# A change to a kernel

A Trainium2 kernel in raw Bass. Each change is traced through the code before it is run; then its result is given, and at the end why.

## The inputs

From the reference program:

~~~python
kernel_name = 'mk_dlrm_tower_d1_rec_r8_4e91fe'
~~~

The reference program's inputs, by name, type and shape:

~~~text
dense_ctx: float32 [512, 16]
ids: int32 [512, 39]
tbl_0: float32 [125000, 16]
tbl_1: float32 [1250, 16]
tbl_2: float32 [1000, 16]
tbl_3: float32 [1000, 16]
tbl_4: float32 [1250, 16]
tbl_5: float32 [12500, 16]
tbl_6: float32 [12500, 16]
tbl_7: float32 [1250, 16]
tbl_8: float32 [1000, 16]
tbl_9: float32 [1250, 16]
tbl_10: float32 [1000, 16]
tbl_11: float32 [1000, 16]
tbl_12: float32 [1000, 16]
tbl_13: float32 [12500, 16]
tbl_14: float32 [12500, 16]
tbl_15: float32 [1000, 16]
tbl_16: float32 [1000, 16]
tbl_17: float32 [1250, 16]
tbl_18: float32 [12500, 16]
tbl_19: float32 [125000, 16]
tbl_20: float32 [1250, 16]
tbl_21: float32 [1250, 16]
tbl_22: float32 [12500, 16]
tbl_23: float32 [12500, 16]
tbl_24: float32 [125000, 16]
tbl_25: float32 [1000, 16]
tbl_26: float32 [1000, 16]
tbl_27: float32 [1250, 16]
tbl_28: float32 [12500, 16]
tbl_29: float32 [125000, 16]
tbl_30: float32 [1250, 16]
tbl_31: float32 [1250, 16]
tbl_32: float32 [12500, 16]
tbl_33: float32 [125000, 16]
tbl_34: float32 [125000, 16]
tbl_35: float32 [12500, 16]
tbl_36: float32 [125000, 16]
tbl_37: float32 [125000, 16]
tbl_38: float32 [1000, 16]
W_top1: float32 [400, 512]
b_top1: float32 [512]
W_top2: float32 [512, 256]
b_top2: float32 [256]
W_top3: float32 [256, 1]
L0_rec_w0: float32 [1521, 128]
L0_rec_w1: float32 [4992, 128]
L0_rec_w2: float32 [4992, 128]
L0_rec_b0: float32 [128]
L0_rec_b1: float32 [128]
L0_rec_b2: float32 [128]
~~~

## The kernel

This version passes the check below. Parts that the changes do not touch are left out, as marked.

~~~python
from contextlib import ExitStack
import concourse.bass as bass
from concourse import mybir
ALU = mybir.AluOpType
ACT = mybir.ActivationFunctionType
F32 = mybir.dt.float32
I32 = mybir.dt.int32
AX_X = mybir.AxisListType.X
P = 128
BATCH = 512
FIELDS = 39
EMB = 16
UNITS = 128
LAYERS = 3
TILE_B = 32
TILES = BATCH // TILE_B
N = TILE_B * EMB
H = N // 2
GROUP = P // TILE_B
GROUPS = -(-FIELDS // GROUP)
LAST_GROUP = FIELDS - GROUP * (GROUPS - 1)
SHIFTS = FIELDS // 2 + 1
PER_STEP = 3
STEPS0 = -(-SHIFTS // PER_STEP)
SHIFT_OF = [[k + STEPS0 * j for j in range(PER_STEP) if k + STEPS0 * j < SHIFTS] for k in range(STEPS0)]
WIDE = PER_STEP * FIELDS
NARROW = len(SHIFT_OF[-1]) * FIELDS
XT_ROWS = FIELDS + SHIFTS - 1
LOADS0 = [(0, 2), (2, 4), (4, 6), (6, 7)]
PAIR_GROUPS = 3
PAIRS = GROUP * PAIR_GROUPS
PLAIN_IN = [3, 3, 0, 0, 3, 0, 0, 3, 0, 0, 3]
def chunks():
    out, field, p = [], 2 * PAIRS, 0
    for n in PLAIN_IN:
        out.append(("D", field, n) if n else ("P", p, 4))
        field, p = field + n, p + (not n)
    return out
CHUNKS = chunks()
NCH = len(CHUNKS)
XB_ROW = [sum(n for _, _, n in CHUNKS[:c]) for c in range(NCH + 1)]
FIRST_P = PLAIN_IN.index(0)
LAST_P = NCH - 1 - PLAIN_IN[::-1].index(0)
NP = PAIRS // 2
STEPS = 2 * NCH
RING = 14
RING_AT = [0, 3, 6, 10, 0, 3, 7, 11, 0, 4, 8, 11, 0, 3, 7, 11, 0, 4, 8, 0, 4, 10]
def ring_back(s):
    n = CHUNKS[s % NCH][2]
    for d in range(1, STEPS + 1):
        r = (s - d) % STEPS
        if RING_AT[r] < RING_AT[s] + n and RING_AT[s] < RING_AT[r] + CHUNKS[r % NCH][2]:
            return d
RING_BACK = [ring_back(s) for s in range(STEPS)]
SUM_SLOTS = 2
QUADS = [q for q in ((0, PAIRS // GROUP, GROUP), (PAIRS // GROUP, 1, PAIRS % GROUP)) if q[2]]
LEFT, RIGHT = slice(0, UNITS // 2), slice(UNITS // 2, UNITS)
N1, N2 = slice(0, H), slice(H, N)
TOP1, TOP2 = 512, 256
DENSE = 16
DENSE_AT = 32
def pair_fields(p):
    q, j = p // 2, 2 * (p % 2)
    return [(2 * GROUP * q + j + r, 2 * GROUP * q + GROUP + j + r) for r in range(2)]
def build(nc, ids_in, base_in, masks_in, table, xt, xq, dense_t, w0a, w0b, w1, w2, b0, b1, b2,
          wt1, bt1, wt2, bt2, wt3, out):
    ctx = ExitStack()
    with ctx:
        def sb(name, shape, dt=F32):
            return ctx.enter_context(nc.sbuf_tensor(name, shape, dt))
        def pb(name):
            return ctx.enter_context(nc.psum_tensor(name, [P, N], F32))
        def sem(name):
            return ctx.enter_context(nc.semaphore(name))
# ... lines 75 to 83 left out
        xb = sb("xb", [P, FIELDS, N])
        z = sb("z", [P, RING, N])
        sums = sb("sums", [P, SUM_SLOTS, 3, 2, H])
# ... lines 87 to 110 left out
        acc0 = pb("acc0")
        acc = [None, pb("acc1"), pb("acc2")]
        mix_ps = pb("mix_ps")
        p7_ps = pb("p7_ps")
        t_ps = [pb("t0_ps"), pb("t1_ps")]
        nrm_ps = pb("nrm_ps")
        nrm, root, prod, half, dsum = (
            nrm_ps[:, r * LAYERS * TILE_B:(r + 1) * LAYERS * TILE_B].rearrange("p (k b) -> p k b", k=LAYERS)
            for r in range(5))
        dsum_alone = t_ps[1][:, 0:LAYERS * TILE_B].rearrange("p (k b) -> p k b", k=LAYERS)
        h1_ps = [acc0, acc[1], mix_ps, p7_ps]
        ids_loaded, masks_loaded = sem("ids_loaded"), sem("masks_loaded")
        rows_ready, rows_seen = sem("rows_ready"), sem("rows_seen")
        rows_gathered, last_gathered = sem("rows_gathered"), sem("last_gathered")
        mixed_step, mixed_ready = sem("mixed_step"), sem("mixed_ready")
        xt_written, xq_written = sem("xt_written"), sem("xq_written")
        w0a_loaded, w0b_loaded = sem("w0a_loaded"), sem("w0b_loaded")
        w_loaded = [None, sem("w1_loaded"), sem("w2_loaded")]
        bias_loaded, small_loaded = sem("bias_loaded"), sem("small_loaded")
        w0_ready = sem("w0_ready")
        s_step = [None, sem("s1_step"), sem("s2_step")]
        ones_ready, pads_ready = sem("ones_ready"), sem("pads_ready")
        x3_loaded, x3_copied = sem("x3_loaded"), sem("x3_copied")
        xr_loaded = [sem(f"xr_loaded{g}") for g in range(len(LOADS0))]
        xb_loaded = [sem(f"xb_loaded{c}") for c in range(NCH)]
        z0_ready = sem("z0_ready")
        z_ready, z_used = sem("z_ready"), sem("z_used")
        sums_ready = sem("sums_ready")
        acc0_ready = sem("acc0_ready")
        cross_ready, p1_ready, u2_ready = sem("cross_ready"), sem("p1_ready"), sem("u2_ready")
        v_step, v_used = sem("v_step"), sem("v_used")
        scaled_ready = sem("scaled_ready")
        t1_ready, t0_ready = sem("t1_ready"), sem("t0_ready")
        sq_ready = [sem(f"sq_ready{k}") for k in range(LAYERS)]
        raw_ready = [sem("raw_ready0"), None, sem("raw_ready2")]
        ssum_ready = [sem(f"ssum_ready{k}") for k in range(LAYERS)]
        dsum_ready = sem("dsum_ready")
# ... lines 148 to 150 left out
        h1_acc, h1_ready = sem("h1_acc"), sem("h1_ready")
        h2_acc, h2_ready = sem("h2_acc"), sem("h2_ready")
        y_acc, y_ready, y_written = sem("y_acc"), sem("y_ready"), sem("y_written")
        def at_first(i):
            return isinstance(i, int) and i == 0
        def chunks_to(i, k, c):
            return STEPS * i + (k - 1) * NCH + c + 1
        def mix_no(i, k):
            return 2 * i + k - 1
        def layers_of(first=False, last=False):
            return (1 if last else 0), (2 if first else 3)
        def load_x(engine, i):
            blk = xt[bass.ds(i, 1), :, :].rearrange("a m n -> (a m) n")
            src = bass.AP(blk.tensor, blk.offset, [[0, PER_STEP], [N, FIELDS], [1, N]])
            engine.dma_start(x3[:, :], src).then_inc(x3_loaded, 16)
        def load_shifted(engine, i, g):
            k0, k1 = LOADS0[g]
            shifts = len(SHIFT_OF[k1 - 1])
            blk = xt[bass.ds(i, 1), :, :].rearrange("a m n -> (a m) n")
            src = bass.AP(blk.tensor, blk.offset + k0 * N, [[STEPS0 * N, shifts], [N, FIELDS], [1, (k1 - k0) * N]])
            engine.dma_start(xr[0:shifts * FIELDS, k0:k1, :].rearrange("p k n -> p (k n)"),
                             src).then_inc(xr_loaded[g], 16)
        block = ctx.enter_context(nc.Block())
        @block.gpsimd
        def _(pool):
            nc.gpsimd.memset(ones[:, :], 1.0).then_inc(ones_ready, 1)
            pool.wait_ge(ids_loaded, 32)
            def gather(i, groups):
                if groups[0] == 0:
                    if not at_first(i):
                        pool.wait_ge(xt_written, 64 * i)
                        pool.wait_ge(mixed_ready, i)
                    nc.gpsimd.tensor_tensor(rows_of[:, :], ids_sb[:, bass.ts(i, GROUPS)], base_sb[:, :],
                                            ALU.add).then_inc(rows_ready, 1)
                    pool.wait_ge(rows_ready, i + 1)
                    pool.sem_inc(rows_seen, 1)
                for g in groups:
                    n = P if g < GROUPS - 1 else LAST_GROUP * TILE_B
                    nc.gpsimd.indirect_dma_start(
                        gathered[0:n, g, :], None, table[:, :],
                        bass.IndirectOffsetOnAxis(rows_of[0:n, g:g + 1], 0)
                        ).then_inc(rows_gathered if g < GROUPS - 1 else last_gathered, 16)
            def over_row(x):
                return x.rearrange("p (a b) -> p a b", a=1).broadcast_to([P, PAIR_GROUPS, EMB])
            def mix_rows(i):
                both = gathered[:, 0:2 * PAIR_GROUPS, :].rearrange("p (q s) d -> p q s d", s=2)
                pool.wait_ge(rows_gathered, 16 * (GROUPS - 1) * (i + 1))
                if at_first(i):
                    pool.wait_ge(masks_loaded, 16)
                else:
                    pool.wait_ge(xq_written, 16 * i)
                nc.gpsimd.tensor_tensor(masked[:, :, :], both[:, :, 1, :], over_row(masks[:, 1:2]),
                                        ALU.mult).then_inc(mixed_step, 1)
                nc.gpsimd.tensor_tensor(mixed[:, :, :], both[:, :, 0, :], over_row(masks[:, 0:1]),
                                        ALU.mult).then_inc(mixed_step, 1)
                pool.wait_ge(mixed_step, 2 * i + 2)
                nc.gpsimd.tensor_tensor(mixed[:, :, :], mixed[:, :, :], masked[:, :, :],
                                        ALU.add).then_inc(mixed_ready, 1)
            def pair_sums(i, k, c):
                p = CHUNKS[c][1]
                at = RING_AT[(k - 1) * NCH + c]
                n = (k - 1) * NP + p
                b11, t3 = z[:, at:at + 2, N1], z[:, at:at + 2, N2]
                b2 = z[:, at + 2:at + 4, :].rearrange("p r (h n) -> p h r n", h=2)
                t2, t41 = sums[:, n % SUM_SLOTS, 0, :, :], sums[:, n % SUM_SLOTS, 1:3, :, :]
                pool.wait_ge(z_ready, chunks_to(i, k, c))
                before = [(kk, cc) for kk in (1, 2) for cc in range(NCH) if CHUNKS[cc][0] == "P"]
                kk, cc = before[(n - SUM_SLOTS) % len(before)]
                if n >= SUM_SLOTS:
                    pool.wait_ge(z_used, chunks_to(i, kk, cc))
                elif not at_first(i):
                    pool.wait_ge(z_used, chunks_to(i - 1, kk, cc))
                done = 2 * (2 * NP * i + n)
                nc.gpsimd.tensor_tensor(t2, t3, b11, ALU.add).then_inc(sums_ready, 1)
                pool.wait_ge(sums_ready, done + 1)
                t2_twice = t2.rearrange("p (a r) n -> p a r n", a=1).broadcast_to([P, 2, 2, H])
                nc.gpsimd.tensor_tensor(t41, b2, t2_twice, ALU.subtract).then_inc(sums_ready, 1)
            def tile(i, mix=True, gathers=True, last=False):
                for k in (1, 2):
                    for c in range(NCH):
                        if CHUNKS[c][0] == "D":
                            continue
                        pair_sums(i, k, c)
                        if k == 1 and c == FIRST_P and mix:
                            mix_rows(i + 1)
                        if k == 1 and c == LAST_P and gathers:
                            gather(i + 2, range(0, 5))
                        if k == 2 and c == LAST_P and gathers:
                            gather(i + 2, range(5, GROUPS))
                        if k == 2 and c == FIRST_P + 1 and last:
                            nc.gpsimd.memset(xb[:, 3:5, :], 0.0).then_inc(pads_ready, 1)
            gather(0, range(GROUPS))
            mix_rows(0)
            gather(1, range(GROUPS))
            tile(0)
            with pool.Fori(1, TILES - 2) as i:
                tile(i)
            tile(TILES - 2, gathers=False)
            tile(TILES - 1, mix=False, gathers=False, last=True)
        @block.sync
        def _(sp):
# ... lines 252 to 257 left out
            def write_rows(i):
                def write(first, g0, g1, fields=GROUP):
                    blk = xt[bass.ds(i, 1), first:first + (g1 - g0 - 1) * GROUP + fields, :].rearrange(
                        "a (g f) (b d) -> (a f b) g d", f=fields, d=EMB)
                    sp.dma_start(blk, gathered[0:fields * TILE_B, g0:g1, :]).then_inc(xt_written, 16)
                full, rest = divmod(SHIFTS - 1, GROUP)
                sp.wait_ge(rows_gathered, 16 * (GROUPS - 1) * (i + 1))
                write(0, 0, GROUPS - 1)
                write(FIELDS, 0, full)
                write(FIELDS + full * GROUP, full, full + 1, rest)
                sp.wait_ge(last_gathered, 16 * (i + 1))
                write((GROUPS - 1) * GROUP, GROUPS - 1, GROUPS, LAST_GROUP)
            def write_mixed(i):
                sp.wait_ge(mixed_ready, i + 1)
                blk = xq[bass.ds(i, 1), :, :].rearrange("a m n -> (a m) n")
                sp.dma_start(blk.rearrange("(q f) (b d) -> (f b) q d", f=GROUP, d=EMB),
                             mixed[:, :, :]).then_inc(xq_written, 16)
            def load_layer0(i):
                load_x(sp, i)
                for g in range(len(LOADS0)):
                    load_shifted(sp, i, g)
            def load_rows(c, blk, first, rows, at):
                src = blk[first:first + rows, :].rearrange("m n -> (m n)")
                sp.dma_start(xb[:, at:at + rows, :].rearrange("p m n -> p (m n)"),
                             bass.AP(src.tensor, src.offset, [[0, P], [1, rows * N]])).then_inc(xb_loaded[c], 16)
            def load_chunk(i, c):
                t, d, rows = CHUNKS[c]
                plain = xt[bass.ds(i, 1), :, :].rearrange("a m n -> (a m) n")
                mix = xq[bass.ds(i, 1), :, :].rearrange("a m n -> (a m) n")
                if t == "D":
                    load_rows(c, plain, d, rows, XB_ROW[c])
                else:
                    load_rows(c, mix, 2 * d, 2, XB_ROW[c])
                    load_rows(c, plain, pair_fields(d)[0][1], 2, XB_ROW[c] + 2)
# ... lines 292 to 305 left out
            def load_fields(i):
                sp.wait_ge(xq_written, 16 * (i + 1))
                for c in range(NCH):
                    sp.wait_ge(z_ready, chunks_to(i - 1, 2, c))
                    load_chunk(i, c)
            with sp.Fori(1, TILES - 1) as i:
                load_fields(i)
                write_rows(i + 1)
                write_mixed(i + 1)
                sp.wait_ge(xt_written, 64 * (i + 2))
                sp.wait_ge(acc0_ready, i + 1)
                load_layer0(i + 1)
            load_fields(TILES - 1)
            sp.wait_ge(z_ready, chunks_to(TILES - 1, 2, 0))
            sp.dma_start(wt1_sb, wt1[0:LAYERS * P, :].rearrange("(k p) o -> p k o", p=P)
                         ).then_inc(small_loaded, 16)
            sp.wait_ge(z_ready, chunks_to(TILES - 1, 2, 2))
            sp.dma_start(wt2_sb, wt2.rearrange("(k p) o -> p k o", p=P)).then_inc(small_loaded, 16)
            sp.wait_ge(pads_ready, 1)
            for j in range(TOP1 // P):
                r = slice(j * DENSE_AT, j * DENSE_AT + DENSE)
                sp.dma_start(wt1d_sb[r, :], wt1[LAYERS * P:LAYERS * P + DENSE, j * P:(j + 1) * P]
                             ).then_inc(small_loaded, 16)
                sp.dma_start(dense_sb[r, :], dense_t).then_inc(small_loaded, 16)
            sp.wait_ge(y_ready, 1)
            sp.dma_start(out.rearrange("b a -> a b"), y_sb).then_inc(y_written, 16)
            sp.wait_ge(y_written, 16)
        @block.scalar
        def _(act):
# ... lines 335 to 349 left out
            def evacuate0(i):
                act.wait_ge(acc0_ready, i + 1)
                if not at_first(i):
                    act.wait_ge(t0_ready, i)
                    act.wait_ge(feat_ready, i)
                nc.scalar.activation(sq[:, 0, :], acc0[:, :], ACT.Square, bias=bias[:, 0:1]).then_inc(sq_ready[0], 1)
                nc.scalar.activation(traw0[:, :], acc0[:, :], ACT.Identity,
                                     bias=bias[:, 0:1]).then_inc(raw_ready[0], 1)
            def copy_x(i):
                act.wait_ge(x3_loaded, 16 * (i + 1))
                if isinstance(i, int) and i == 1:
                    act.wait_ge(feat_ready, 1)
                else:
                    act.wait_ge(z_ready, STEPS * (i - 1))
                nc.scalar.copy(t_ps[1][0:WIDE, :], x3[:, :]).then_inc(x3_copied, 1)
            def carry(i, k):
                n = mix_no(i, k)
                act.wait_ge(z_used, chunks_to(i, k, LAST_P))
                if not (at_first(i) and k == 1):
                    act.wait_ge(v_step, 5 * n)
                    act.wait_ge(v_used, n)
                nc.scalar.copy(cross[RIGHT, N2], mix_ps[LEFT, N2]).then_inc(cross_ready, 1)
                nc.scalar.copy(p7_ps[RIGHT, N2], mix_ps[LEFT, N1]).then_inc(cross_ready, 1)
                act.wait_ge(v_step, 5 * n + 2)
                nc.scalar.copy(cross[LEFT, N1], cross[RIGHT, N2]).then_inc(u2_ready, 1)
                nc.scalar.copy(v[LEFT, N1], mix_ps[RIGHT, N1]).then_inc(p1_ready, 1)
            def evacuate1(i, last=False):
                act.wait_ge(v_used, mix_no(i, 1) + 1)
                if not last:
                    act.wait_ge(z0_ready, len(LOADS0) * (i + 2))
                nc.scalar.copy(t_ps[1][:, :], raw12[:, :]).then_inc(t1_ready, 1)
                if not at_first(i):
                    act.wait_ge(ssum_ready[2], i)
                nc.scalar.activation(sq[:, 1, :], raw12[:, :], ACT.Square).then_inc(sq_ready[1], 1)
            def evacuate2(i):
                act.wait_ge(scaled_ready, i + 1)
                act.wait_ge(ssum_ready[1], i + 1)
                nc.scalar.activation(sq[:, 1, :], raw12[:, :], ACT.Square, bias=bias[:, 2:3]).then_inc(sq_ready[2], 1)
                nc.scalar.activation(raw12[:, :], raw12[:, :], ACT.Identity,
                                     bias=bias[:, 2:3]).then_inc(raw_ready[2], 1)
            def square_root(event, k0, k1):
                act.wait_ge(nrm_ready, event + 1)
                nc.scalar.activation(root[:, k0:k1, :], nrm[:, k0:k1, :], ACT.Sqrt).then_inc(root_ready, 1)
            def tile(i, first=False, last=False):
                if not first:
                    carry(i - 1, 2)
                    evacuate2(i - 1)
                if not last:
                    copy_x(i + 1)
                carry(i, 1)
                evacuate1(i, last)
                if not last:
                    evacuate0(i + 1)
                square_root(i + 1, *layers_of(first, last))
            evacuate0(0)
            square_root(0, 0, 1)
            tile(0, first=True)
            with act.Fori(1, TILES - 1) as i:
                tile(i)
            tile(TILES - 1, last=True)
            carry(TILES - 1, 2)
            evacuate2(TILES - 1)
            square_root(TILES + 1, 2, 3)
# ... lines 413 to 421 left out
            act.wait_ge(y_acc, 1)
            nc.scalar.copy(y_sb, nrm_ps[0:1, :]).then_inc(y_ready, 1)
        @block.vector
        def _(dve):
            def over_d(x):
                return x.rearrange("p (b a) -> p b a", a=1).broadcast_to([P, TILE_B, EMB])
            def by_sample(x):
                return x.rearrange("p (b d) -> p b d", d=EMB)
            def mixed_weights(k, part):
                for q, groups, count in QUADS:
                    rows = w_sb[k][:, 2 * GROUP * q:2 * GROUP * (q + groups), :].rearrange(
                        "p (q s j) o -> p q s j o", s=2, j=GROUP)
                    a11, a21 = rows[:, :, 0, 0:count, LEFT], rows[:, :, 0, 0:count, RIGHT]
                    a12, a22 = rows[:, :, 1, 0:count, LEFT], rows[:, :, 1, 0:count, RIGHT]
                    mine = slice(GROUP * q, GROUP * q + groups * count)
                    s1, s2, s4 = (s_sb[k][:, r, mine, :].rearrange("p (q j) o -> p q j o", j=count) for r in range(3))
                    if part:
                        dve.wait_ge(s_step[k], part * len(QUADS))
                    else:
                        dve.wait_ge(w_loaded[k], 16)
                    out_, x, y, op = [(s1, a21, a22, ALU.add), (s2, s1, a11, ALU.subtract),
                                      (s4, a12, s2, ALU.subtract), (a21, a11, a21, ALU.subtract)][part]
                    nc.vector.tensor_tensor(out_, x, y, op).then_inc(s_step[k], 1)
            def products0(i, groups):
                if at_first(i):
                    dve.wait_ge(x3_loaded, 16)
                    x = x3[:, :]
                else:
                    dve.wait_ge(x3_copied, i)
                    x = t_ps[1][0:WIDE, :]
                for g in groups:
                    k0, k1 = LOADS0[g]
                    n = WIDE if k1 < STEPS0 else NARROW
                    dve.wait_ge(xr_loaded[g], 16 * (i + 1))
                    nc.vector.tensor_tensor(
                        xr[0:n, k0:k1, :],
                        x[0:n, :].rearrange("p (a n) -> p a n", a=1).broadcast_to([n, k1 - k0, N]),
                        xr[0:n, k0:k1, :], ALU.mult).then_inc(z0_ready, 1)
            def products(i, k, c):
                s = (k - 1) * NCH + c
                (kind, _, n), at = CHUNKS[c], RING_AT[s]
                if c == 0:
                    dve.wait_ge(t0_ready if k == 1 else t1_ready, i + 1)
                if k == 1:
                    dve.wait_ge(xb_loaded[c], (16 if kind == "D" else 32) * (i + 1))
                back = RING_BACK[s]
                if back <= s:
                    dve.wait_ge(z_used, STEPS * i + s - back + 1)
                elif not at_first(i):
                    dve.wait_ge(z_used, STEPS * (i - 1) + s - back + 1 + STEPS)
                nc.vector.tensor_tensor(
                    z[:, at:at + n, :],
                    t_ps[k - 1][:, :].rearrange("p (a n) -> p a n", a=1).broadcast_to([P, n, N]),
                    xb[:, XB_ROW[c]:XB_ROW[c] + n, :], ALU.mult).then_inc(z_ready, 1)
            def shared_sums(i, k):
                n = mix_no(i, k)
                dve.wait_ge(cross_ready, 2 * n + 1)
                nc.vector.tensor_tensor(cross[RIGHT, N2], cross[RIGHT, N2], mix_ps[RIGHT, N1],
                                        ALU.add).then_inc(v_step, 1)
                dve.wait_ge(v_step, 5 * n + 1)
                nc.vector.tensor_tensor(cross[RIGHT, N2], cross[RIGHT, N2], mix_ps[RIGHT, N2],
                                        ALU.add).then_inc(v_step, 1)
                dve.wait_ge(v_step, 5 * n + 2)
                dve.wait_ge(cross_ready, 2 * n + 2)
                nc.vector.tensor_tensor(v[RIGHT, N1], cross[RIGHT, N2], p7_ps[RIGHT, N1], ALU.add).then_inc(v_step, 1)
                dve.wait_ge(v_step, 5 * n + 3)
                nc.vector.tensor_tensor(v[RIGHT, N2], v[RIGHT, N1], p7_ps[RIGHT, N2], ALU.add).then_inc(v_step, 1)
                dve.wait_ge(u2_ready, n + 1)
                nc.vector.tensor_tensor(v[LEFT, N2], cross[LEFT, N1], mix_ps[LEFT, N1], ALU.add).then_inc(v_step, 1)
            def add_shared(i, k):
                n = mix_no(i, k)
                dve.wait_ge(z_used, chunks_to(i, k, NCH - 1))
                dve.wait_ge(v_step, 5 * n + 5)
                dve.wait_ge(p1_ready, n + 1)
                if k == 1:
                    nc.vector.scalar_tensor_tensor(raw12[:, :], acc[1][:, :], bias[:, 1:2], v[:, :],
                                                   ALU.add, ALU.add).then_inc(v_used, 1)
                else:
                    nc.vector.tensor_tensor(acc[2][:, :], acc[2][:, :], v[:, :], ALU.add).then_inc(v_used, 1)
                    dve.wait_ge(v_used, n + 1)
                    nc.vector.tensor_tensor(by_sample(raw12[:, :]), by_sample(acc[2][:, :]),
                                            over_d(rnorm[:, 1, :]), ALU.mult).then_inc(scaled_ready, 1)
            def sum_squares(k, i):
                dve.wait_ge(sq_ready[k], i + 1)
                nc.vector.tensor_reduce(ssum[:, k, :], by_sample(sq[:, min(k, 1), :]),
                                        axis=AX_X, op=ALU.add).then_inc(ssum_ready[k], 1)
            def sum_d(k, i, into=dsum):
                if k != 1:
                    dve.wait_ge(raw_ready[k], i + 1)
                nc.vector.tensor_reduce(into[:, k, :], by_sample((traw0 if k == 0 else raw12)[:, :]),
                                        axis=AX_X, op=ALU.add).then_inc(dsum_ready, 1)
            def norm_sums(k, i):
                sum_d(k, i)
                sum_squares(k, i)
            def normalize(event, k0, k1, dsum=dsum):
                if k0 == 0:
                    dve.wait_ge(dsum_ready, 1 if at_first(event) else 3 * event)
                else:
                    dve.wait_ge(dsum_ready, LAYERS * TILES - (2 - k0))
                dve.wait_ge(root_ready, event + 1)
                nc.vector.reciprocal(inv[:, k0:k1, :], root[:, k0:k1, :]).then_inc(norm_step, 1)
                dve.wait_ge(norm_step, 4 * event + 1)
                nc.vector.tensor_tensor(prod[:, k0:k1, :], nrm[:, k0:k1, :], inv[:, k0:k1, :],
                                        ALU.mult).then_inc(norm_step, 1)
                dve.wait_ge(norm_step, 4 * event + 2)
                nc.vector.scalar_tensor_tensor(half[:, k0:k1, :], prod[:, k0:k1, :], -0.5, inv[:, k0:k1, :],
                                               ALU.mult, ALU.mult).then_inc(norm_step, 1)
                dve.wait_ge(norm_step, 4 * event + 3)
                nc.vector.scalar_tensor_tensor(rnorm[:, k0:k1, :], half[:, k0:k1, :], 1.5, inv[:, k0:k1, :],
                                               ALU.add, ALU.mult).then_inc(norm_step, 1)
                dve.wait_ge(norm_step, 4 * event + 4)
                cols = feat[:, bass.ds(event, 1), :, :].rearrange("p a k b -> p (a k) b")
                nc.vector.tensor_tensor(cols[:, k0:k1, :], dsum[:, k0:k1, :], rnorm[:, k0:k1, :],
                                        ALU.mult).then_inc(feat_ready, 1)
            def scale0(i):
                nc.vector.scalar_tensor_tensor(by_sample(t_ps[0][:, :]), by_sample(acc0[:, :]), bias[:, 0:1],
                                               over_d(rnorm[:, 0, :]), ALU.add, ALU.mult).then_inc(t0_ready, 1)
            def tile(i, first=False, last=False):
                for c in range(NCH):
                    products(i, 1, c)
                    if c == 2 and not first:
                        shared_sums(i - 1, 2)
                    if c == 5 and not first:
                        add_shared(i - 1, 2)
                    if c == 6 and not first:
                        norm_sums(2, i - 1)
                    if c >= NCH - 4 and first:
                        mixed_weights(2, c - NCH + 4)
                    if c == 8 and not last:
                        products0(i + 1, (0,))
                    if c == 10 and not last:
                        products0(i + 1, (1, 2, 3,))
                shared_sums(i, 1)
                add_shared(i, 1)
                for c in range(NCH):
                    products(i, 2, c)
                    if c == 4:
                        norm_sums(1, i)
                    if c == 6 and not last:
                        norm_sums(0, i + 1)
                    if c == 10:
                        normalize(i + 1, *layers_of(first, last))
                        if not last:
                            scale0(i + 1)
            dve.wait_ge(w0a_loaded, 16)
            dve.wait_ge(w0b_loaded, 16)
            nc.vector.tensor_tensor(w0_sb[:, :, :], w0_sb[:, :, :], w0m, ALU.add).then_inc(w0_ready, 1)
            for part in range(4):
                mixed_weights(1, part)
            products0(0, range(len(LOADS0)))
# ... lines 572 to 585 left out
        def _(pe):
            def layer0(i):
                if not at_first(i):
                    pe.wait_ge(raw_ready[0], i)
                    pe.wait_ge(t0_ready, i)
                for g, (k0, k1) in enumerate(LOADS0):
                    pe.wait_ge(z0_ready, len(LOADS0) * i + g + 1)
                    for k in range(k0, k1):
                        n = WIDE if k < STEPS0 - 1 else NARROW
                        for o in (LEFT, RIGHT):
                            last = nc.tensor.matmul(acc0[o, :], w0_sb[0:n, k, o], xr[0:n, k, :],
                                                    start=(k == 0), stop=(k == STEPS0 - 1))
                last.then_inc(acc0_ready, 1)
            def direct(i, k, c):
                _, field, n = CHUNKS[c]
                at = RING_AT[(k - 1) * NCH + c]
                for r in range(n):
                    for o in (LEFT, RIGHT):
                        last = nc.tensor.matmul(acc[k][o, :], w_sb[k][:, field + r, o], z[:, at + r, :],
                                                start=(c == 0 and r == 0), stop=(c == NCH - 1 and r == n - 1),
                                                skip_group_check=True)
                last.then_inc(z_used, 1)
            def pairs(i, k, c):
                p = CHUNKS[c][1]
# ... lines 610 to 613 left out
                def block(bank, side, cols, weights, moving, start=False, stop=False):
                    return nc.tensor.matmul(bank[side, cols], weights, moving, start=start, stop=stop,
                                            skip_group_check=True)
                for r, (a, b) in enumerate(pair_fields(p)):
                    s4 = s_sb[k][:, 2, 2 * p + r, :]
                    block(acc[k], LEFT, N1, w_sb[k][:, b, LEFT], z[:, at + 2 + r, N1])
                    block(mix_ps, RIGHT, N1, w_sb[k][:, a, LEFT], z[:, at + r, N1], first and r == 0, final and r == 1)
                    block(acc[k], LEFT, N2, s4, z[:, at + 2 + r, N2])
                    block(p7_ps, RIGHT, N1, w_sb[k][:, a, RIGHT], z[:, at + r, N2], first and r == 0, final and r == 1)
                done = 2 * (2 * NP * i + n)
                pe.wait_ge(sums_ready, done + 1)
                block(mix_ps, LEFT, N2, s_sb[k][:, 1, 2 * p, :], sums[:, slot, 0, 0, :], first, final)
                block(mix_ps, RIGHT, N2, s_sb[k][:, 1, 2 * p + 1, :], sums[:, slot, 0, 1, :], False, final)
                pe.wait_ge(sums_ready, done + 2)
                for r, (a, b) in enumerate(pair_fields(p)):
                    block(mix_ps, LEFT, N1, s_sb[k][:, 0, 2 * p + r, :], sums[:, slot, 2, r, :], False, final and r == 1)
                    last = block(acc[k], RIGHT, N1, w_sb[k][:, b, RIGHT], sums[:, slot, 1, r, :])
                last.then_inc(z_used, 1)
            def layer(i, k, chunks, first=False):
                for c in chunks:
                    if c == 0 and not at_first(i):
                        if k == 1:
                            pe.wait_ge(v_used, mix_no(i - 1, 1) + 1)
                        else:
                            pe.wait_ge(scaled_ready, i)
                    if first and c == 0:
                        pe.wait_ge(s_step[k], 4 * len(QUADS))
                    if c == FIRST_P and not (at_first(i) and k == 1):
                        pe.wait_ge(v_step, 5 * mix_no(i, k))
                        pe.wait_ge(p1_ready, mix_no(i, k))
                    pe.wait_ge(z_ready, chunks_to(i, k, c))
                    if CHUNKS[c][0] == "D":
                        direct(i, k, c)
                    else:
                        pairs(i, k, c)
            def add_partitions(event, k0, k1):
                for k in range(k0, k1):
                    pe.wait_ge(ssum_ready[k], event - k + 1)
                if not at_first(event):
                    pe.wait_ge(feat_ready, event)
                for o in (LEFT, RIGHT):
                    last = nc.tensor.matmul(nrm_ps[o, k0 * TILE_B:k1 * TILE_B], ones[:, :],
                                            ssum[:, k0:k1, :].rearrange("p k b -> p (k b)"),
                                            start=True, stop=True)
                last.then_inc(nrm_ready, 1)
            def tile(i, first=False, last=False):
                layer(i, 1, range(NCH), first)
                if not last:
                    layer0(i + 1)
                layer(i, 2, range(0, 7), first)
                add_partitions(i + 1, *layers_of(first, last))
                layer(i, 2, range(7, NCH), first)
            pe.wait_ge(w0_ready, 1)
            pe.wait_ge(ones_ready, 1)
            layer0(0)
            add_partitions(0, 0, 1)
            tile(0, first=True)
            with pe.Fori(1, TILES - 1) as i:
                tile(i)
            tile(TILES - 1, last=True)
            pe.wait_ge(small_loaded, 13 * 16)
            pe.wait_ge(feat_ready, TILES + 1)
            pe.wait_ge(raw_ready[0], TILES)
            pe.wait_ge(v_used, mix_no(TILES - 1, 1) + 1)
            for j in range(TOP1 // P):
                o = slice(j * P, (j + 1) * P)
                if j == 2:
                    pe.wait_ge(v_step, 5 * mix_no(TILES, 1))
                    pe.wait_ge(p1_ready, mix_no(TILES, 1))
                    add_partitions(TILES + 1, 2, 3)
                for k in range(LAYERS - 1):
                    nc.tensor.matmul(h1_ps[j][:, :], wt1_sb[:, k, o], feat[:, k:k + TILES, k, :],
                                     start=(k == 0), stop=False)
            for j in range(TOP1 // P):
                r = slice(j * DENSE_AT, (j + 1) * DENSE_AT)
                nc.tensor.matmul(h1_ps[j][:, :], wt1d_sb[r, :], dense_sb[r, :], start=False, stop=False)
            pe.wait_ge(feat_ready, TILES + 2)
            for j in range(TOP1 // P):
                o = slice(j * P, (j + 1) * P)
                nc.tensor.matmul(h1_ps[j][:, :], wt1_sb[:, LAYERS - 1, o], feat[:, LAYERS - 1:LAYERS - 1 + TILES, LAYERS - 1, :],
                                 start=False, stop=True).then_inc(h1_acc, 1)
            for k in range(TOP1 // P):
                pe.wait_ge(h1_ready, k + 1)
                for j in range(TOP2 // P):
                    last = nc.tensor.matmul(t_ps[j][:, :], wt2_sb[:, k, j * P:(j + 1) * P], h1[:, k, :],
# ... lines 699 to 701 left out
            for k in range(TOP2 // P):
                pe.wait_ge(h2_ready, k + 1)
                last = nc.tensor.matmul(nrm_ps[0:1, :], wt3_sb[:, k:k + 1], h2[:, k, :],
                                        start=(k == 0), stop=(k == TOP2 // P - 1))
            last.then_inc(y_acc, 1)
def kernel(**inputs):
# ... lines 708 to 733 left out
        "dense_t": np.ascontiguousarray(a["dense_ctx"].T), "w0a": w0a, "w0b": w0b,
        "w1": a["L0_rec_w1"], "w2": a["L0_rec_w2"], "b0": a["L0_rec_b0"], "b1": a["L0_rec_b1"],
        "b2": a["L0_rec_b2"], "wt1": a["W_top1"], "bt1": a["b_top1"], "wt2": a["W_top2"], "bt2": a["b_top2"],
        "wt3": a["W_top3"],
    }
    nc = bacc.Bacc("TRN2", target_bir_lowering=False, num_devices=1, dynamic_dma_scratch_size=4096)
    t = {n: nc.dram_tensor(f"in_{n}", v.shape, mb.dt.from_np(v.dtype), kind="ExternalInput").ap()
         for n, v in ins.items()}
    xt = nc.dram_tensor("xt", [TILES, XT_ROWS, N], mb.dt.float32, kind="Internal").ap()
    xq = nc.dram_tensor("xq", [TILES, PAIRS, N], mb.dt.float32, kind="Internal").ap()
    out = nc.dram_tensor("out_y", [BATCH, 1], mb.dt.float32, kind="ExternalOutput").ap()
    build(nc, t["ids"], t["base"], t["masks"], t["table"], xt, xq, t["dense_t"], t["w0a"], t["w0b"], t["w1"], t["w2"],
          t["b0"], t["b1"], t["b2"], t["wt1"], t["bt1"], t["wt2"], t["bt2"], t["wt3"], out)
    r = run(nc, [{f"in_{n}": v for n, v in ins.items()}], core_ids=[0])
    return r.results[0]["out_y"]
~~~

## The check

Each version is built for the chip and then run in the instruction-level simulator with its race detector on. The run must end, and the outputs must be finite and agree with the reference within bounds. A version can fail by a data race, a semaphore race, a deadlock, NaN or inf, wrong values, a read of memory that it has not written, or a refusal by the build. The simulator fills memory that was never written with NaN and refuses most reads of bytes that still belong to an earlier tile. The race detector takes semaphore waits and drains, with what follows from them, as order. Queue order serves between TensorE's matmuls and transposes, except in the row-tile case below; on another engine it does not order a compute instruction's write after an earlier compute instruction's read, whatever the distance. It also counts as data races, when nothing orders them, two engines on one PSUM bank and 32-partition quadrant, reads included; two matmuls from different row tiles of one tiling mode into one bank and quadrant; and two Pool instructions in which different Q7 cores both read or both write the same 16 partitions, the cores being counted from each operand's start partition. A wait on an engine's compute instruction covers its earlier compute instructions. Most reads of SBUF or PSUM bytes last written under another tensor's name are refused, padding included.

## Change 1, to the kernel above

~~~diff
--- before.py
+++ after.py
@@ -27,24 +27,36 @@
 NARROW = len(SHIFT_OF[-1]) * FIELDS
 XT_ROWS = FIELDS + SHIFTS - 1
 LOADS0 = [(0, 2), (2, 4), (4, 6), (6, 7)]
-PAIR_GROUPS = 3
-PAIRS = GROUP * PAIR_GROUPS
-PLAIN_IN = [3, 3, 0, 0, 3, 0, 0, 3, 0, 0, 3]
+PAIRS = 14
+PAIR_GROUPS = -(-PAIRS // GROUP)
+PLAIN_IN = [2, 0, 3, 0, 0, 0, 0, 3, 0, 0, 3]
+def pair_fields(p):
+    q, j = p // 2, 2 * (p % 2)
+    return [(2 * GROUP * q + j + r, 2 * GROUP * q + GROUP + j + r) for r in range(2)]
 def chunks():
-    out, field, p = [], 2 * PAIRS, 0
+    out, p = [], 0
+    paired = [m for p in range(PAIRS // 2) for ab in pair_fields(p) for m in ab]
+    plain = [m for m in range(FIELDS) if m not in paired]
     for n in PLAIN_IN:
-        out.append(("D", field, n) if n else ("P", p, 4))
-        field, p = field + n, p + (not n)
+        out.append(("D", plain[0], n) if n else ("P", p, 4))
+        plain, p = plain[n:], p + (not n)
     return out
 CHUNKS = chunks()
 NCH = len(CHUNKS)
 XB_ROW = [sum(n for _, _, n in CHUNKS[:c]) for c in range(NCH + 1)]
+def chunk_of(row):
+    return next(c for c in range(NCH) if XB_ROW[c + 1] > row)
+PADS_AT = next(c for c in range(chunk_of(4), NCH) if CHUNKS[c][0] == "P")
 FIRST_P = PLAIN_IN.index(0)
 LAST_P = NCH - 1 - PLAIN_IN[::-1].index(0)
 NP = PAIRS // 2
 STEPS = 2 * NCH
+PAIR_CHUNKS = [(k, c) for k in (1, 2) for c in range(NCH) if CHUNKS[c][0] == "P"]
+T2_LATER = {(1, 5): 0, (1, 9): 0}
+VECTOR_T2 = [kc for kc in PAIR_CHUNKS if kc in T2_LATER]
+POOL_T2 = [kc for kc in PAIR_CHUNKS if kc not in T2_LATER]
 RING = 14
-RING_AT = [0, 3, 6, 10, 0, 3, 7, 11, 0, 4, 8, 11, 0, 3, 7, 11, 0, 4, 8, 0, 4, 10]
+RING_AT = [0, 2, 6, 9, 0, 4, 8, 0, 3, 7, 0, 0, 2, 6, 9, 0, 4, 8, 0, 3, 7, 11]
 def ring_back(s):
     n = CHUNKS[s % NCH][2]
     for d in range(1, STEPS + 1):
@@ -59,9 +71,6 @@
 TOP1, TOP2 = 512, 256
 DENSE = 16
 DENSE_AT = 32
-def pair_fields(p):
-    q, j = p // 2, 2 * (p % 2)
-    return [(2 * GROUP * q + j + r, 2 * GROUP * q + GROUP + j + r) for r in range(2)]
 def build(nc, ids_in, base_in, masks_in, table, xt, xq, dense_t, w0a, w0b, w1, w2, b0, b1, b2,
           wt1, bt1, wt2, bt2, wt3, out):
     ctx = ExitStack()
@@ -118,6 +127,7 @@
             nrm_ps[:, r * LAYERS * TILE_B:(r + 1) * LAYERS * TILE_B].rearrange("p (k b) -> p k b", k=LAYERS)
             for r in range(5))
         dsum_alone = t_ps[1][:, 0:LAYERS * TILE_B].rearrange("p (k b) -> p k b", k=LAYERS)
+        b11_ps = [None, acc0[:, :], t_ps[0][:, :]]
         h1_ps = [acc0, acc[1], mix_ps, p7_ps]
         ids_loaded, masks_loaded = sem("ids_loaded"), sem("masks_loaded")
         rows_ready, rows_seen = sem("rows_ready"), sem("rows_seen")
@@ -135,7 +145,7 @@
         xb_loaded = [sem(f"xb_loaded{c}") for c in range(NCH)]
         z0_ready = sem("z0_ready")
         z_ready, z_used = sem("z_ready"), sem("z_used")
-        sums_ready = sem("sums_ready")
+        b11_copied, vector_t2, pool_t2, t41_ready = sem("b11_copied"), sem("vector_t2"), sem("pool_t2"), sem("t41_ready")
         acc0_ready = sem("acc0_ready")
         cross_ready, p1_ready, u2_ready = sem("cross_ready"), sem("p1_ready"), sem("u2_ready")
         v_step, v_used = sem("v_step"), sem("v_used")
@@ -157,6 +167,18 @@
             return STEPS * i + (k - 1) * NCH + c + 1
         def mix_no(i, k):
             return 2 * i + k - 1
+        def t2_count(i, k, c):
+            mine = VECTOR_T2 if (k, c) in T2_LATER else POOL_T2
+            return len(mine) * i + mine.index((k, c)) + 1
+        def t41_count(i, k, c):
+            return len(PAIR_CHUNKS) * i + PAIR_CHUNKS.index((k, c)) + 1
+        def wait_slot(engine, i, k, c):
+            n = PAIR_CHUNKS.index((k, c))
+            kk, cc = PAIR_CHUNKS[n - SUM_SLOTS]
+            if n >= SUM_SLOTS:
+                engine.wait_ge(z_used, chunks_to(i, kk, cc))
+            elif not at_first(i):
+                engine.wait_ge(z_used, chunks_to(i - 1, kk, cc))
         def layers_of(first=False, last=False):
             return (1 if last else 0), (2 if first else 3)
         def load_x(engine, i):
@@ -213,18 +235,15 @@
                 b11, t3 = z[:, at:at + 2, N1], z[:, at:at + 2, N2]
                 b2 = z[:, at + 2:at + 4, :].rearrange("p r (h n) -> p h r n", h=2)
                 t2, t41 = sums[:, n % SUM_SLOTS, 0, :, :], sums[:, n % SUM_SLOTS, 1:3, :, :]
-                pool.wait_ge(z_ready, chunks_to(i, k, c))
-                before = [(kk, cc) for kk in (1, 2) for cc in range(NCH) if CHUNKS[cc][0] == "P"]
-                kk, cc = before[(n - SUM_SLOTS) % len(before)]
-                if n >= SUM_SLOTS:
-                    pool.wait_ge(z_used, chunks_to(i, kk, cc))
-                elif not at_first(i):
-                    pool.wait_ge(z_used, chunks_to(i - 1, kk, cc))
-                done = 2 * (2 * NP * i + n)
-                nc.gpsimd.tensor_tensor(t2, t3, b11, ALU.add).then_inc(sums_ready, 1)
-                pool.wait_ge(sums_ready, done + 1)
+                wait_slot(pool, i, k, c)
+                if (k, c) in T2_LATER:
+                    pool.wait_ge(vector_t2, t2_count(i, k, c))
+                else:
+                    pool.wait_ge(z_ready, chunks_to(i, k, c))
+                    nc.gpsimd.tensor_tensor(t2, t3, b11, ALU.add).then_inc(pool_t2, 1)
+                    pool.wait_ge(pool_t2, t2_count(i, k, c))
                 t2_twice = t2.rearrange("p (a r) n -> p a r n", a=1).broadcast_to([P, 2, 2, H])
-                nc.gpsimd.tensor_tensor(t41, b2, t2_twice, ALU.subtract).then_inc(sums_ready, 1)
+                nc.gpsimd.tensor_tensor(t41, b2, t2_twice, ALU.subtract).then_inc(t41_ready, 1)
             def tile(i, mix=True, gathers=True, last=False):
                 for k in (1, 2):
                     for c in range(NCH):
@@ -234,10 +253,10 @@
                         if k == 1 and c == FIRST_P and mix:
                             mix_rows(i + 1)
                         if k == 1 and c == LAST_P and gathers:
-                            gather(i + 2, range(0, 5))
+                            gather(i + 2, range(0, 8))
                         if k == 2 and c == LAST_P and gathers:
-                            gather(i + 2, range(5, GROUPS))
-                        if k == 2 and c == FIRST_P + 1 and last:
+                            gather(i + 2, range(8, GROUPS))
+                        if k == 2 and c == PADS_AT and last:
                             nc.gpsimd.memset(xb[:, 3:5, :], 0.0).then_inc(pads_ready, 1)
             gather(0, range(GROUPS))
             mix_rows(0)
@@ -316,10 +335,10 @@
                 sp.wait_ge(acc0_ready, i + 1)
                 load_layer0(i + 1)
             load_fields(TILES - 1)
-            sp.wait_ge(z_ready, chunks_to(TILES - 1, 2, 0))
+            sp.wait_ge(z_ready, chunks_to(TILES - 1, 2, chunk_of(2)))
             sp.dma_start(wt1_sb, wt1[0:LAYERS * P, :].rearrange("(k p) o -> p k o", p=P)
                          ).then_inc(small_loaded, 16)
-            sp.wait_ge(z_ready, chunks_to(TILES - 1, 2, 2))
+            sp.wait_ge(z_ready, chunks_to(TILES - 1, 2, chunk_of(6)))
             sp.dma_start(wt2_sb, wt2.rearrange("(k p) o -> p k o", p=P)).then_inc(small_loaded, 16)
             sp.wait_ge(pads_ready, 1)
             for j in range(TOP1 // P):
@@ -362,6 +381,15 @@
                 else:
                     act.wait_ge(z_ready, STEPS * (i - 1))
                 nc.scalar.copy(t_ps[1][0:WIDE, :], x3[:, :]).then_inc(x3_copied, 1)
+            def copy_b11(i, k):
+                for c in range(NCH):
+                    if (k, c) in T2_LATER:
+                        act.wait_ge(z_ready, chunks_to(i, k, c))
+                        if not at_first(i) or t2_count(0, k, c) > 1:
+                            act.wait_ge(vector_t2, t2_count(i, k, c) - 1)
+                        at = RING_AT[(k - 1) * NCH + c]
+                        nc.scalar.copy(b11_ps[k].rearrange("p (r n) -> p r n", r=2), z[:, at:at + 2, N1]
+                                       ).then_inc(b11_copied, 1)
             def carry(i, k):
                 n = mix_no(i, k)
                 act.wait_ge(z_used, chunks_to(i, k, LAST_P))
@@ -396,10 +424,12 @@
                     evacuate2(i - 1)
                 if not last:
                     copy_x(i + 1)
+                copy_b11(i, 1)
                 carry(i, 1)
                 evacuate1(i, last)
                 if not last:
                     evacuate0(i + 1)
+                copy_b11(i, 2)
                 square_root(i + 1, *layers_of(first, last))
             evacuate0(0)
             square_root(0, 0, 1)
@@ -473,6 +503,16 @@
                     z[:, at:at + n, :],
                     t_ps[k - 1][:, :].rearrange("p (a n) -> p a n", a=1).broadcast_to([P, n, N]),
                     xb[:, XB_ROW[c]:XB_ROW[c] + n, :], ALU.mult).then_inc(z_ready, 1)
+            def later_t2(i, k, c):
+                for kk, cc in VECTOR_T2:
+                    if kk == k and cc + T2_LATER[kk, cc] == c:
+                        at = RING_AT[(k - 1) * NCH + cc]
+                        slot = PAIR_CHUNKS.index((k, cc)) % SUM_SLOTS
+                        wait_slot(dve, i, k, cc)
+                        dve.wait_ge(b11_copied, t2_count(i, k, cc))
+                        nc.vector.tensor_tensor(sums[:, slot, 0, :, :], z[:, at:at + 2, N2],
+                                                b11_ps[k].rearrange("p (r n) -> p r n", r=2),
+                                                ALU.add).then_inc(vector_t2, 1)
             def shared_sums(i, k):
                 n = mix_no(i, k)
                 dve.wait_ge(cross_ready, 2 * n + 1)
@@ -539,27 +579,31 @@
             def tile(i, first=False, last=False):
                 for c in range(NCH):
                     products(i, 1, c)
-                    if c == 2 and not first:
+                    later_t2(i, 1, c)
+                    if c == 1 and not first:
                         shared_sums(i - 1, 2)
-                    if c == 5 and not first:
+                    if c == 3 and not first:
                         add_shared(i - 1, 2)
-                    if c == 6 and not first:
+                    if c == 7 and not first:
                         norm_sums(2, i - 1)
                     if c >= NCH - 4 and first:
                         mixed_weights(2, c - NCH + 4)
                     if c == 8 and not last:
                         products0(i + 1, (0,))
+                    if c == 9 and not last:
+                        products0(i + 1, (1,))
                     if c == 10 and not last:
-                        products0(i + 1, (1, 2, 3,))
+                        products0(i + 1, (2, 3,))
                 shared_sums(i, 1)
                 add_shared(i, 1)
                 for c in range(NCH):
                     products(i, 2, c)
+                    later_t2(i, 2, c)
                     if c == 4:
                         norm_sums(1, i)
                     if c == 6 and not last:
                         norm_sums(0, i + 1)
-                    if c == 10:
+                    if c == 8:
                         normalize(i + 1, *layers_of(first, last))
                         if not last:
                             scale0(i + 1)
@@ -620,11 +664,10 @@
                     block(mix_ps, RIGHT, N1, w_sb[k][:, a, LEFT], z[:, at + r, N1], first and r == 0, final and r == 1)
                     block(acc[k], LEFT, N2, s4, z[:, at + 2 + r, N2])
                     block(p7_ps, RIGHT, N1, w_sb[k][:, a, RIGHT], z[:, at + r, N2], first and r == 0, final and r == 1)
-                done = 2 * (2 * NP * i + n)
-                pe.wait_ge(sums_ready, done + 1)
+                pe.wait_ge(vector_t2 if (k, c) in T2_LATER else pool_t2, t2_count(i, k, c))
                 block(mix_ps, LEFT, N2, s_sb[k][:, 1, 2 * p, :], sums[:, slot, 0, 0, :], first, final)
                 block(mix_ps, RIGHT, N2, s_sb[k][:, 1, 2 * p + 1, :], sums[:, slot, 0, 1, :], False, final)
-                pe.wait_ge(sums_ready, done + 2)
+                pe.wait_ge(t41_ready, t41_count(i, k, c))
                 for r, (a, b) in enumerate(pair_fields(p)):
                     block(mix_ps, LEFT, N1, s_sb[k][:, 0, 2 * p + r, :], sums[:, slot, 2, r, :], False, final and r == 1)
                     last = block(acc[k], RIGHT, N1, w_sb[k][:, b, RIGHT], sums[:, slot, 1, r, :])
@@ -660,9 +703,9 @@
                 layer(i, 1, range(NCH), first)
                 if not last:
                     layer0(i + 1)
-                layer(i, 2, range(0, 7), first)
+                layer(i, 2, range(0, 6), first)
                 add_partitions(i + 1, *layers_of(first, last))
-                layer(i, 2, range(7, NCH), first)
+                layer(i, 2, range(6, NCH), first)
             pe.wait_ge(w0_ready, 1)
             pe.wait_ge(ones_ready, 1)
             layer0(0)
@@ -740,7 +783,7 @@
     t = {n: nc.dram_tensor(f"in_{n}", v.shape, mb.dt.from_np(v.dtype), kind="ExternalInput").ap()
          for n, v in ins.items()}
     xt = nc.dram_tensor("xt", [TILES, XT_ROWS, N], mb.dt.float32, kind="Internal").ap()
-    xq = nc.dram_tensor("xq", [TILES, PAIRS, N], mb.dt.float32, kind="Internal").ap()
+    xq = nc.dram_tensor("xq", [TILES, GROUP * PAIR_GROUPS, N], mb.dt.float32, kind="Internal").ap()
     out = nc.dram_tensor("out_y", [BATCH, 1], mb.dt.float32, kind="ExternalOutput").ap()
     build(nc, t["ids"], t["base"], t["masks"], t["table"], xt, xq, t["dense_t"], t["w0a"], t["w0b"], t["w1"], t["w2"],
           t["b0"], t["b1"], t["b2"], t["wt1"], t["bt1"], t["wt2"], t["bt2"], t["wt3"], out)
~~~

### Trace

1. Hunks in order.
- Constants: `PAIRS` 12 to 14, `PAIR_GROUPS` 4, new `PLAIN_IN`, `chunks()`, `chunk_of`, `PADS_AT`, `PAIR_CHUNKS`, `T2_LATER`, `RING_AT`. These affect `xb`, `z`, `s_sb`, `mixed`, `xq`.
- `b11_ps` names `acc0` for k=1.
- `sums_ready` is split into `pool_t2`, `vector_t2`, `t41_ready`; `b11_copied` is new.
- Helpers `t2_count`, `t41_count`, `wait_slot`.
- Pool: `pair_sums` rewritten, gathers split 0-7 and 8-9, pad memset at `PADS_AT`.
- SP: tail waits use `chunk_of`.
- ACT: `copy_b11`.
- DVE: `later_t2`; `shared_sums`, `add_shared`, `norm_sums(2)`, `products0`, `normalize` moved.
- PE: waits renamed, `add_partitions` moved after chunk 5.
- `xq` has 16 rows.

2. Chunks. The seven zeros of `PLAIN_IN` match `PAIRS // 2` = 7. Pair p=6 gives q=3, j=0, so (24,28),(25,29). The plain fields are 26, 27, 30..38, which is 11 = 2+3+3+3. The D chunks are (26,2), (30,3), (33,3), (36,3), each a contiguous run. `XB_ROW` is 0,2,6,9,13,17,21,25,28,32,36,39 and ends at `FIELDS`. Chunk 0 and chunk 10 are D, so `start=(c == 0 and r == 0)` and the stop in `direct` still happen.

3. Mixed rows. `both` reads gathered groups 0..7 of 10, all full 128-partition groups. `xq` row is 4q+f; `load_rows(c, mix, 2 * d, 2, ...)` with d=6 takes rows 12,13, which are q=3, f=0,1. Those are fields 24/28 and 25/29. Rows 14,15 are written and never loaded. Correct.

4. Weights. `QUADS` is now (0,3,4),(3,1,2), so each part makes two increments. `part * len(QUADS)` waits 2, 4, 6 and PE waits `4 * len(QUADS)` = 8. The second quad takes w rows 24..31 with count 2 and `mine` = 12:14. Part 3 rewrites only fields 24,25, leaving 26,27 plain. PE indexes `2 * p + r` = 12,13 for p=6. Matching.

5. Does the ring overwrite live data? Ranges by step: 0-2, 2-6, 6-9, 9-13, 0-4, 4-8, 8-12, 0-3, 3-7, 7-11, 0-3; then 0-2, 2-6, 6-9, 9-13, 0-4, 4-8, 8-12, 0-3, 3-7, 7-11, 11-14. All are within 14. Step 1 looks back to step 19 (d=4): in tile i it waits 22(i-1)+1-4+1+22 = 22i-2, the count after step 19. Step 8 looks back to step 5, step 11 to step 10. `ring_back` takes the nearest overlap and `z_used` is monotone, so older overlaps are covered.

6. `z` has a new reader, ACT's `copy_b11`. Is that read finished when `z_used` rises? PE waits `vector_t2`, whose instruction waited `b11_copied`, incremented by that copy. The Pool read of b2 is covered by PE's `t41_ready` wait. Yes.

7. `sums` slots. Pair indices are (1,1)=0, (1,3)=1, (1,4)=2, (1,5)=3, (1,6)=4, (1,8)=5, (1,9)=6, then 7..13. DVE writes t2 at n=3 and n=6. For n=3, `wait_slot` asks for `z_used` of (1,3), reached only after Pool's t41 at n=1. For n=0 in tile i, index -2 is (2,8) of tile i-1; 14 is even, so parity carries over. Pool at n=5 waits (1,5), which covers DVE's write. Pool reads t2 of (1,5) after `vector_t2` 2i+1, and that increment follows the DVE product of b2 as well.

8. Operand rules for `later_t2`. Inputs are `z` (SBUF) and `acc0` (PSUM), output SBUF. The Trainium skill, on PSUM, allows a VectorE instruction one tensor from PSUM; there is one. `acc0` split as r=2 gives [128,2,256], equal to `z[:, at:at + 2, N1]`. ACT writes fp32. The Pool instructions touch no PSUM.

9. Is `acc0` free in k=1? Its contents for tile i are last read by `evacuate0(i)` and `scale0(i)`, the latter in tile i-1 at k=2, c=8 (prologue for tile 0). `copy_b11(i,1)` waits `z_ready` of (1,5), later on DVE, so `scale0(i)` is covered. ACT's own earlier reads need an order too: `norm_sums(0, i)` waits `raw_ready[0]` and `sq_ready[0]` before that same `z_ready`; for tile 0 its call lies in lines left out, though `normalize(0)` and `scale0(0)` need its result.

10. The two copies in a tile. (1,5) waits `vector_t2` ≥ 2i (skipped at tile 0), (1,9) waits ≥ 2i+1. DVE waits `b11_copied` 2i+1 and 2i+2. At tile 1 the values are 2, 3 and 3, 4; at tile 15: 30, 31 and 31, 32. PE's next `acc0` write is `layer0(i + 1)`, issued after `pairs` for (1,9), which waited `vector_t2` 2i+2. DVE's read and ACT's write are therefore finished, and no bank overlap arises. After tile 15 the same waits precede `h1_ps[0]`.

11. Can DVE at c=5 wait for ever? It needs ACT past `carry(i-1,2)`, `evacuate2(i-1)`, `copy_x(i+1)`. Carry needs `v_step` from `shared_sums` at c=1; `evacuate2` needs `scaled_ready` from `add_shared` at c=3. `add_shared` needs `z_used` of (2,10) of tile i-1, with no dependence on tile i. `copy_x(i+1)` needs `x3_loaded`, hence SP's `write_mixed(i + 1)`, hence Pool's `mix_rows(i + 1)` after (1,1). Of tile i that needs only product (1,1); the slots, gathers and `xq_written` that it also waits for come from earlier work. No cycle in the loop. For tile 0 the SP prologue is left out; whether `load_x` for tile 1 waits on a late chunk cannot be seen.

12. PE at c=1 waits `v_step` for (i-1,2). DVE reaches `shared_sums` after products 0 and 1, whose ring waits concern tile i-1 only. Product 4 waits step 1, after it. Then (1,9): slot n=6 waits (1,6), independent of (1,9). `products0` at c=8 needs `x3_copied`, and ACT issues `copy_x` before `copy_b11`. Free.

13. k=2. `add_partitions(i+1)` follows PE chunk 5 and waits `norm_sums(0, i + 1)` at DVE c=6. Products 6, 7, 8 wait steps 14, 15, 16, i.e. chunks 3, 4, 5, all before it. `normalize` at c=8 therefore sees `root_ready`. Moving PE's split from 7 to 6 matches: a split after chunk 5 is enough for product 8.

14. Bank `nrm_ps`. DVE's `sum_d` writes precede `sum_squares`, whose `ssum_ready` PE waits for; DVE touches the bank next in `normalize`, after `root_ready`. `dsum_ready` reaches 3(i+1) by c=6. `norm_sums(2, i-1)` at c=7 reads `raw12`; `add_shared(i,1)` overwrites it after `z_used` of (1,10), which follows a later `z_ready`. Ordered.

15. Gathers. Groups 0..7 at (1,9) follow `mixed_ready` i+2 and `xt_written` 64(i+2). Groups 8 and 9 follow later. The total on `rows_gathered` stays nine per tile. `rows_of` is rewritten only after `last_gathered` via `xt_written`.

16. Tail. `chunk_of(4)`=1, so `PADS_AT`=1; Pool has waited `z_ready` of (2,1), the last read of rows 3,4. `chunk_of(2)`=1 and `chunk_of(6)`=2. Where `wt1_sb` and `wt2_sb` lie is left out; 3 and 2 rows of 2 KiB fit these waits.

17. Space. `s_sb` grows by 1536 bytes per layer if sized by `PAIRS`, and the mixed tiles slightly. The allocations are partly left out, so no total can be formed; the reduced `dynamic_dma_scratch_size=4096` suggests little slack. `pairs` lines defining `first`, `final`, `slot` are also left out.

18. Weighing. No fault follows from the printed lines. The riskiest new access is ACT writing `acc0` while it serves layer 0; `pe.wait_ge(vector_t2 ...)` before `layer0(i + 1)`, with the `z_ready` wait in front of the copy, closes it. What remains is SBUF space and the unseen SP prologue. The forecast is a pass.

Verdict before the run: it passes the check (chance of passing: 82 in 100).

### Result

The version passed the check. It also gave the right result on a Trainium2 chip.

## Why change 1 passed

A near version failed with a data race:

~~~text
RaceCondition: Single-core race (core 0)
WRITE(xb) without proper synchronization with prior op READ(xb) which is DVE instruction #845, but this WRITE is only synchronized with DVE instructions through #844. The current op is SDMA packets on HWDGE queue of SP (qSPDynamicHW) engines 0,1,2,3,4,5,6,7,8,9,10,11,12,13,14,15 (#452 on engine 0).
Prior Instruction I-1561 : DVE TensorTensor wait:S[z_used]>=341 out=[dt.float32@z_set+1024:[[7168, 128], [1, 2048]]] in=[dt.float32@t1_ps_set:[[512, 128], [0, 4], [1, 512]], dt.float32@xb_set+1024:[[19968, 128], [1, 2048]]] op=AluOpType.mult  update:S[z_ready]++1
[cut]
~~~

From that version to this one:

~~~diff
--- before.py
+++ after.py
@@ -45,4 +45,7 @@
 NCH = len(CHUNKS)
 XB_ROW = [sum(n for _, _, n in CHUNKS[:c]) for c in range(NCH + 1)]
+def chunk_of(row):
+    return next(c for c in range(NCH) if XB_ROW[c + 1] > row)
+PADS_AT = next(c for c in range(chunk_of(4), NCH) if CHUNKS[c][0] == "P")
 FIRST_P = PLAIN_IN.index(0)
 LAST_P = NCH - 1 - PLAIN_IN[::-1].index(0)
@@ -254,5 +257,5 @@
                         if k == 2 and c == LAST_P and gathers:
                             gather(i + 2, range(8, GROUPS))
-                        if k == 2 and c == FIRST_P + 1 and last:
+                        if k == 2 and c == PADS_AT and last:
                             nc.gpsimd.memset(xb[:, 3:5, :], 0.0).then_inc(pads_ready, 1)
             gather(0, range(GROUPS))
@@ -333,8 +336,8 @@
                 load_layer0(i + 1)
             load_fields(TILES - 1)
-            sp.wait_ge(z_ready, chunks_to(TILES - 1, 2, 0))
+            sp.wait_ge(z_ready, chunks_to(TILES - 1, 2, chunk_of(2)))
             sp.dma_start(wt1_sb, wt1[0:LAYERS * P, :].rearrange("(k p) o -> p k o", p=P)
                          ).then_inc(small_loaded, 16)
-            sp.wait_ge(z_ready, chunks_to(TILES - 1, 2, 2))
+            sp.wait_ge(z_ready, chunks_to(TILES - 1, 2, chunk_of(6)))
             sp.dma_start(wt2_sb, wt2.rearrange("(k p) o -> p k o", p=P)).then_inc(small_loaded, 16)
             sp.wait_ge(pads_ready, 1)
~~~

The change cuts chunk 0 from 3 rows to 2, so `XB_ROW` begins 0, 2, 6. The tail reuses `xb` for top weights. `wt1_sb` holds 3 × 512 fp32, three rows of `xb`; its placement is left out, but `chunk_of(2)` and the message point to rows 0 to 2. Row 2 now belongs to chunk 1.

The near version waited `chunks_to(TILES - 1, 2, 0)` = 342, DVE #844. The unsynchronized read, #845, is on `t1_ps`, `xb_set+1024`, 2048 elements: layer 2, rows 2 to 5, chunk 1. Its `z_used` wait of 341 is 330 + 12 - 2 + 1. The writing DMA is the `wt1_sb` load: it is the SP load that follows the wait of 342, and the only DMA whose wait value the repair raises directly. `chunk_of(2)` = 1 raises the wait to 343, which covers that read. In the earlier kernel the literal 0 was enough, because chunk 0 held rows 0 to 2. `chunk_of(6)` is 2, the old literal, so that edit alters nothing here.

`PADS_AT` removes a second fault of the near version, which the message does not report: `FIRST_P + 1` is now 2, a D chunk skipped by `continue`, so the memset would never issue and `pads_ready` would hold SP for ever.

The deciding rule comes from the message: a DMA write must be ordered, here by a wait, after the last engine read of those bytes.

The trace in hindsight. The forecast was right. Step 16 decided it: `chunk_of(2)`=1, `chunk_of(6)`=2 and `PADS_AT`=1 recount correctly, though it rested on the left-out placement of `wt1_sb` and `wt2_sb`. It did not set the new waits against the old literals, so the lost row 2 and the never-issued memset went unnamed; step 18 ranked the `acc0` copy as riskiest instead. The pass settles, for the check, the doubts of steps 9, 11 and 17: the left-out prologue, the SP loads for tile 1, and SBUF space. The chip result was also right.

To carry over. When a change resizes the chunks of a buffer that is later reused under other names, recompute which chunk last reads each reused row, and check that every wait or guard written as a literal chunk number still names that chunk and still fires.
